# A change to a kernel

A Trainium2 kernel in Tile. Each change is traced through the code before it is run; then its result is given, and at the end why.

## The inputs

From the reference program:

~~~python
kernel_name = 'mk_gnn_resnorm_d1_gnn_r16_4ca5b6'
~~~

The reference program's inputs, by name, type and shape:

~~~text
x: float32 [3125, 768]
src: int32 [53125]
dst: int32 [53125]
edge_type_3: int32 [53125]
L0_gnn_W1: float32 [3, 768, 768]
L0_gnn_q1: float32 [768, 4]
L0_gnn_k1: float32 [768, 4]
L0_gnn_b1: float32 [768]
L0_gnn_W2: float32 [3, 768, 768]
L0_gnn_q2: float32 [768, 1]
L0_gnn_k2: float32 [768, 1]
L0_gnn_b2: float32 [768]
~~~

## The kernel

This version passes the check below. Parts that the changes do not touch are left out, as marked.

~~~python
from bisect import bisect_right
from contextlib import ExitStack
import concourse.bass as bass
import concourse.tile as tile
from concourse import mybir
from concourse._compat import with_exitstack
from concourse.masks import make_identity
F32 = mybir.dt.float32
F32R = mybir.dt.float32r
F16 = mybir.dt.float16
BF = mybir.dt.bfloat16
I32 = mybir.dt.int32
AF = mybir.ActivationFunctionType
ALU = mybir.AluOpType
AX = mybir.AxisListType
ENG = mybir.EngineType
PSUM = bass.MemoryType.PSUM
DRAM = bass.MemoryType.DRAM
P = 128
NEG_SLOPE = 0.2
EPS = 1e-16
LN_EPS = 1e-5
BIG = float(2**100)
NOWHERE = 1 << 13
GRP = 8
class Counted:
    def __init__(self, engine):
        self.engine, self.cycles, self.done = engine, 0, []
    def add(self, i, to, moving):
        n = 1
        for k in to.shape[1:]:
            n *= k
        if moving.dtype == F32:
            n *= 4
            if to.shape[0] <= 32:
                n //= 4
        self.cycles += max(n, 64)
        self.done.append((self.cycles, i.ins.name))
        return i
    def matmul(self, to, weights, moving, **more):
        return self.add(self.engine.matmul(to, weights, moving, **more), to, moving)
    def transpose(self, to, a, unit):
        return self.add(self.engine.transpose(to, a, unit), to, a)
    def before(self, cycles):
        i = bisect_right(self.done, (cycles, "~"))
        return self.done[i - 1][1] if i else None
def _index(ap):
    return bass.IndirectOffsetOnAxis(ap=ap, axis=0)
SL = 17
CAP = SL * P
SLF = 14
FRONT = 256
BACK = CAP + P + 256
WINDOW = ((0,), (0,), (0,), (0, 1), (0, 1), (1,), (1,), (1,), (1, 2), (1, 2), (2,), (2,), (2, 3), (2, 3), (3,), (3,),
          (3,))
NARROW = ((0,), (0, 1), (0, 1), (1, 2), (1, 2), (2,), (2, 3), (3,), (3, 4), (3, 4), (4, 5), (4, 5), (5, 6), (5, 6),
# ... lines 57 to 68 stand in the diff
          "warm": (9, 6),
          "w2": 17.05}
STEPS3 = {"f": -13,
          "marks": -5,
          "q": (-12, -6.4, -3.5, -2),
          "s": (1.9, 2.2, 2.3, 2.4, 5.6, 5.7, 9.5),
          "round": 0.9,
          "r": (16.7, 16.7, 16.72, 17.3, 17.5, 17.6, 17.55, 21.4, 18.96, 21.5),
          "t": (25.6, 25.7, 27.5),
          "d": ((34, 36, 3), (36.4, 39.4, 6), (39.8, 41.2, 3)),
          "y": (41.3, 45, 45.1, 46, 46.1),
          "x": 48}
@with_exitstack
def kernel_body(
    ctx: ExitStack,
    tc: tile.TileContext,
    x: bass.AP,
    x_t: bass.AP,
    w1_t: bass.AP,
    src: bass.AP,
    dst: bass.AP,
    etype: bass.AP,
    layers,
    out: bass.AP,
):
    nc = tc.nc
    N, D = x.shape
    R = layers[0]["W"].shape[0]
    E = src.shape[0]
    NB = (N + P - 1) // P
    NP = NB * P
    DT = D // P
    HALF = D // 2
    l1, l2 = layers
    H1 = l1["H"]
    F1 = D // H1
    EP = 125
    ET = E // EP
    assert EP * ET == E and D % P == 0 and H1 == 4 and l2["H"] == 1 and R == 3
    RW = D + 4
    HW = RW // 2
    EARLY = 6
    GB = NB - 4
    NX = 14
    CW = F1 + 1
    LL = FRONT + E + BACK
    NK = (NB - 1) * SL + SLF
    V, S, G, T = nc.vector, nc.scalar, nc.gpsimd, Counted(nc.tensor)
    OOB = float(1 << 20)
    dram = ctx.enter_context(tc.tile_pool(name="fdram", bufs=1, space=DRAM))
    keep = ctx.enter_context(tc.tile_pool(name="keep", bufs=1))
    first_rows = {0: 0, 1: 1, 2: 2}
    ed_d = dram.tile([4, LL], F32, name="ed_d")
    dr_d = dram.tile([1, LL], BF, name="dr_d")
    tab1 = dram.tile([NP * R, RW], F32, name="ftab1")
    tab2 = dram.tile([NP * R, RW], F32, name="ftab2")
    xb_d = dram.tile([NP + P, D], F32, name="xb_d")
    q1_d = dram.tile([NP + P, H1 * R * 3], BF, name="q1_d")
    w2_d = dram.tile([R * DT * P, 2 * D], F32, name="w2_d")
    ident = keep.tile([P, P], F32, name="fident")
    make_identity(nc, ident)
    row = keep.tile([P, P], F32, name="frow")
    G.iota(row, pattern=[[1, P]], base=0, channel_multiplier=0, allow_small_or_imprecise_dtypes=True)
    col = keep.tile([P, 1], F32, name="fcol")
    G.iota(col, pattern=[[0, 1]], base=0, channel_multiplier=1, allow_small_or_imprecise_dtypes=True)
# ... lines 134 to 155 left out
    PIECES1 = [(0, i * HW, HW) for i in range(4)] + [(1, 0, HW), (1, HW, WB - HW)]
    PIECES2 = [(i * HW, min(HW, 2 * (D + R) - i * HW)) for i in range(4)]
# ... lines 158 to 166 left out
    class Buffers:
# ... lines 168 to 177 left out
        def free(self, *key):
            self.spare.append(self.at.pop(key))
            self.go()
        def go(self):
            while self.waiting and (self.spare or self.waiting[0][0] == "x"):
                kind, i = key = self.waiting.pop(0)
                if kind == "x":
                    x_load(i, share[6 + 2 * i])
                    continue
                self.at[key] = self.spare.pop(0)
                if kind == "W":
# ... lines 189 to 196 left out
    def x_split(b, to):
        xt[b] = to
        raw = xs.pop(b).rearrange("p (t n) -> p t n", t=DT)
        S.copy(to[:, 0], raw)
        V.tensor_sub(to[:, 1], raw, to[:, 0].bitcast(F32))
    def prepare(work, pools, wide, half):
# ... lines 203 to 221 left out
        V.tensor_scalar(dB, di, BIG, None, op0=ALU.mult)
# ... lines 223 to 233 left out
        V.scalar_tensor_tensor(rx, si, float(R), ti, op0=ALU.mult, op1=ALU.add)
# ... lines 235 to 270 left out
    def times(to, a, parts):
        n = 0
        for i, hl in enumerate(parts):
# ... lines 274 to 280 left out
    def weights_kq(buf, work, psum, kqr, kqs, split, piece, rows_out, more):
# ... lines 282 to 290 left out
        def turn(m):
# ... lines 292 to 301 left out
            for c in range(2):
                i = 2 * m + c
                hi, lo = (w[:, :, :F1] for w in heads(t + c, r))
                own = buf["W", i].rearrange("p (h f) -> p h f", h=H1)
                S.copy(hi, own)
                (V if i % 3 == 2 else G).tensor_sub(lo, own, hi.bitcast(F32))
                buf.free("W", i)
            for i in range(2):
# ... lines 310 to 316 left out
                S.copy(to[0], raw)
# ... lines 318 to 322 left out
        def product(m):
            r, t = divmod(2 * m, DT)
            pk = psum.tile([P, 512], F32, name="bank", bufs=2)[:, :2 * P]
            times(pk, kqs, parts.pop(m))
            sm = work.tile([P, 2 * P], F32, name="sm", bufs=2)
            S.copy(sm[:16], pk[:16, :2 * P])
            prod[m] = r, t, sm
        def place(r, t, sm):
# ... lines 331 to 338 left out
            for a, (hi, lo) in ((w[:, :, :H1], [m[:, t:t + 2, o * RW + F1:(o + 1) * RW:CW] for m in weights[k]]),
# ... lines 340 to 342 left out
        def placed(m):
            place(*prod.pop(m))
        warm(STEPS2["warm"][0])
        turn(0)
        turn(1)
        product(0)
        warm(STEPS2["warm"][1])
        turn(2)
        product(1)
        warm(STEPS2["warm"][1])
# ... lines 353 to 358 left out
        for r in range(1, R):
            m = 3 * r
            for j in range(4):
                piece()
                rows_out(1)
                if j < 3:
                    turn(m + j)
# ... lines 366 to 437 left out
    def q_load(b, to):
        a_st[b]["q"] = to
        nc.sync.dma_start(to, a_st[b].pop("at"))
    def feature_rows(t):
        if t < H1:
            return [(0, t * F1, P)]
        o = P - (F1 - P)
        return [(0, (2 * (t - H1)) * F1 + P, F1 - P), (o, (2 * (t - H1) + 1) * F1 + P, F1 - P)]
# ... lines 446 to 469 left out
    def d_row(o, q, b, p, po):
        S.copy(o[:, :HW], po[:, :HW])
        to = tab1[b * P * R:(b + 1) * P * R, :].rearrange("(p r) f -> p r f", r=R)
        nc.sync.dma_start(to[:, p // 2, p % 2 * HW:(p % 2 + 1) * HW], o[:, :HW])
        if p == len(PIECES1) - 1:
            q1s = q.tile([P, H1 * R, 3], BF, name="q1s", bufs=2)
            split3([q1s[:, :, i] for i in range(3)], po[:, HW:HW + H1 * R], q, [P, H1 * R])
            nc.sync.dma_start(q1_d[b * P:(b + 1) * P, :], q1s.rearrange("p k s -> p (k s)"))
    def stretches(rows, at_, a, e):
        i = a
        while i < e:
            c = at_(i) % len(rows)
            k, c = rows[c]
            n = 1
            while i + n < e and rows[at_(i + n) % len(rows)][0] is k and rows[at_(i + n) % len(rows)][1] == c + n:
# ... lines 485 to 487 left out
    def phase1(pre, work, psum, left, due, more):
        st = a_st
# ... lines 490 to 492 left out
        outs = [share[i][:, c * HW:(c + 1) * HW] for i in range(3) for c in range(2)]
        def a_index(b):
            s = st[b]
# ... lines 496 to 500 left out
        def a_index2(b):
            pT = st[b]["pi"]
            c = SL
            V.tensor_scalar(dl[:, b, :], pT[:, c:2 * c], 1.0 / BIG, n_all[:, b:b + 1], op0=ALU.mult,
                            op1=ALU.subtract)
            inv = work.tile([P, SL], F32, name="inv", bufs=2)
            V.tensor_scalar(inv, dl[:, b, :], float(P), OOB, op0=ALU.is_ge, op1=ALU.mult)
# ... lines 508 to 513 left out
        def c_next(b):
            nx, dw = c_st.pop(b)
# ... lines 516 to 519 left out
            V.tensor_scalar(m, nx, 1.0 / BIG, lim, op0=ALU.mult, op1=ALU.min)
            own = work.tile([P, 1], F32, name="own", bufs=2)
            V.tensor_scalar(own, m, BIG, None, op0=ALU.mult)
            V.tensor_scalar(dw[:k], dw[:k], own[:k], 0.0, op0=ALU.is_lt, op1=ALU.add, accum_out=counts[:k, 0:1])
            line = work.tile([32, 32], F32, name="line", bufs=1)
# ... lines 525 to 551 left out
        def a_q(b):
            s = st[b]
# ... lines 554 to 558 left out
        def a_oh(b):
            s = st[b]
# ... lines 561 to 564 left out
        def a_q2(b):
            s = st[b]
# ... lines 567 to 573 left out
        def a_q3(b):
            s = st[b]
# ... lines 576 to 579 left out
            for c in range(2):
                n = min(hs, SL - c * hs)
                V.tensor_tensor(tq[:, c * hs:c * hs + n],
                                pq[:, c, :n * nq].rearrange("p (j h k) -> p j h k", j=n, h=H1),
                                s["oh"][:, c * hs:c * hs + n, None, :].to_broadcast([P, n, H1, R * 3]), op=ALU.mult)
            V.tensor_reduce(pall[:, b], tq, AX.X, ALU.add)
        spare = {NB - 2: dict(name="kq2", bufs=1), NB - 1: dict(name="w2hl", bufs=1)}
        def d_load(b):
            n = {GB + 1: 8, GB + 2: 6}.get(b, 7 if b % 2 else None)
            x_load(b, work.tile([P, D], F32, name="xr", bufs=1) if n is None else share[n])
# ... lines 590 to 612 left out
        def w_split(i):
            w = w2.pop(i)
            r, t = divmod(i, DT)
            if r < WHOLE:
                hl = work.tile([P, 2, D], F32R, name="w2hl", bufs=1)
                S.copy(hl[:, 0, :], w)
                V.tensor_sub(hl[:, 1, :], w, hl[:, 0, :].bitcast(F32))
            for s in range(2):
                j = work.tile([P, D], BF, name="w2j", bufs=1)
                V.scalar_tensor_tensor(j, w, 1.0, kq2[:, s, :], op0=ALU.mult, op1=ALU.mult,
# ... lines 623 to 631 left out
        def when(n, f, *a):
            ev.setdefault(n, []).append((f, a))
# ... lines 634 to 636 left out
        for b in range(NB):
# ... lines 638 to 650 left out
            for n, f in zip(k, (s_load1, q_at, q_load1, a_q, a_oh, a_q2, a_q3)):
# ... lines 652 to 663 left out
        for p, (r, f, n) in enumerate(((0, 0, HW), (0, HW, D - HW), (1, 0, HW), (1, HW, D - HW))):
# ... lines 665 to 667 left out
        for n in range(2, max(max(ev), 6 * NB) + 1):
# ... lines 669 to 673 left out
            while len(due) > (n < 6 * NB - EARLY - 1):
                d_row(outs[len(outs_used) % len(outs)], work, *due.pop(0))
# ... lines 676 to 681 left out
    def phase2(work, psum):
        bias1 = work.tile([P, F1], F32, name="fbias1", bufs=1)
        def bias_load():
            for h in range(H1):
                nc.sync.dma_start(bias1[32 * h:32 * h + 32],
                                  l1["b"][None, h * F1:(h + 1) * F1].to_broadcast([32, F1]))
# ... lines 688 to 697 left out
        st = {}
        blk = {}
# ... lines 700 to 712 left out
            return [(j, WINDOW[j][0]) for j in r] + [(j, WINDOW[j][1]) for j in r if len(WINDOW[j]) > 1]
        def f_load(b, u):
            a, e = part(b, u)
            f = st["f", b, u] = exbuf.tile([H1 * (SL - CUT), 3 * P + 1], F32, name="f", bufs=2)
            nc.sync.dma_start(f[:H1 * (e - a)], at(ed_d, 3, a * P - P - 1, [[P, e - a], [0, H1], [1, 3 * P + 1]],
                                                   start(b, regs)))
        def alpha(b, u):
            if u == 0:
                st["a", b] = work.tile([P, SL, H1], F32, name="a", bufs=2)
            a = st["a", b]
            i, e = (0, CUT + 1) if u == 0 else (CUT + 1, slots(b))
            for i_, e_, g in stretches(ring, lambda j: base(b) + j, i, e):
                key = g.rearrange("p n (h f) -> p n h f", h=H1)[:, :, :, F1]
                V.tensor_add(a[:, i_:e_], pall[:, b, i_:e_], key)
                V.memset(key, 1.0)
            V.scalar_tensor_tensor(als[b % 2][:, 1 + i:1 + e], a[:, i:e], NEG_SLOPE, a[:, i:e], op0=ALU.mult, op1=ALU.max)
        def turn(b, u):
            a, e = part(b, u)
            n = H1 * (e - a)
            pa = st["pa", b, u] = psum.tile([P, 512], F32, name=f"pa{u}", bufs=1)
            for c in range(3):
                T.transpose(pa[:n, c * P:(c + 1) * P],
                            als[b % 2][:, a + c:e + c].rearrange("p j h -> p (j h)"), ident)
        def scan(b, u):
            a, e_ = part(b, u)
            n = H1 * (e_ - a)
            pa, f = st["pa", b, u], st.pop(("f", b, u))[:n]
            F = work.tile([H1 * (SL - CUT), 3 * P], F32, name="F", bufs=1)[:n]
            V.tensor_tensor_scan(F, f[:, 0:3 * P], pa[:n, :3 * P], -3e38, op0=ALU.add, op1=ALU.max)
            B = work.tile([H1 * (SL - CUT), 2 * P], F32, name="B", bufs=1)[:n]
            V.tensor_tensor_scan(B[:, ::-1], f[:, P + 1:3 * P + 1][:, ::-1], F[:, P:3 * P][:, ::-1], -3e38,
                                 op0=ALU.add, op1=ALU.max)
            e = st["e", b, u] = work.tile([H1 * (SL - CUT), P], F32, name="e", bufs=2)[:n]
            V.tensor_sub(e, pa[:n, P:2 * P], B[:, :P])
            S.activation(e, e, AF.Exp)
        def back(b, u):
            e = st.pop(("e", b, u))
            n = e.shape[0]
            T.transpose(st["pa", b, u][:, 3 * P:3 * P + n], e, ident[:n, :n])
        def marks(b):
            o = st["marks", b] = work.tile([P, 24, 32], F32, name="marks", bufs=1)
            n = 0
            for u in range(2):
                at_ = places(b, u)
                i = 0
                while i < len(at_):
                    e, (j, t) = i, at_[i]
                    while e < len(at_) and at_[e] == (j + e - i, t):
                        e += 1
                    V.tensor_tensor(o[:, n + i:n + e, :], row[:, None, 32 * t:32 * t + 32].to_broadcast([P, e - i, 32]),
                                    dl[:, b, j:j + e - i, None].to_broadcast([P, e - i, 32]), op=ALU.is_equal)
                    i = e
                n += len(at_)
        def weigh(b, u):
            a, e_ = part(b, u)
            n = H1 * (e_ - a)
            sel = st["sel", b, u] = work.tile([P, 13, H1, 32], F32, name="sel", bufs=2)
            p = st.pop(("pa", b, u))[:, 3 * P:3 * P + n].rearrange("p (j h) -> p j h", h=H1)
            at_ = places(b, u)
            off = u * len(places(b, 0))
            i = 0
            while i < len(at_):
                e, j = i, at_[i][0]
                while e < len(at_) and at_[e][0] == j + e - i:
                    e += 1
# ... lines 778 to 791 stand in the diff
                    acc[c] = psum.tile([P, 512], F32, name=f"acc{c}", bufs=1)
                last = [x for x in every if x[1] == t][-1]
                for h in range(H1):
                    i_ = T.matmul(acc[c][32 * h:32 * h + 32, t % 2 * CW:(t % 2 + 1) * CW], sel[:, mine.index((j, t)), h, :],
                                  row_at(base(b) + j)[:, h * CW:(h + 1) * CW], start=((j, t) == own[0]),
                                  stop=((j, t) == last), skip_group_check=True)
                    tc.declare_no_dep(i_.ins, landed[b, j], reason="the ones of this slot wait for its rows")
        first_row = work.tile([P, NB], F32, name="first_row", bufs=1)
        moved = work.tile([P, NB], F32, name="moved", bufs=1)
        to2, part2 = (pall[:, c * 7:(c + 1) * 7].rearrange("p b j h -> p (b j h)")[:, :NB * SL].rearrange(
            "p (b j) -> p b j", b=NB) for c in range(2))
        def moves():
            V.tensor_scalar(first_row, n_all[:, :NB], float(R), None, op0=ALU.mult)
            V.tensor_sub(moved[:, 1:], first_row[:, :NB - 1], first_row[:, 1:])
            V.tensor_single_scalar(moved[:, 1:], moved[:, 1:], float(P * R), op=ALU.add)
            V.tensor_copy(to2, ridx)
        def move(b):
            V.tensor_scalar(part2, ridx, first_row[:, b:b + 1], moved[:, b:b + 1], op0=ALU.is_ge, op1=ALU.mult)
            V.tensor_add(to2, to2, part2)
            if b == NB - 1:
# ... lines 812 to 828 stand in the diff
            S.activation(s["ey"], s["y"][:, :, :F1], AF.Exp)
        def busy(n):
            po = banks[0]
            for _ in range(n):
                T.matmul(po[:, :P], ident, ident, start=True, stop=True)
        def turned(s, c):
            for t in range(4):
                T.transpose(s["pt"][:, c, t * P:(t + 1) * P], s["y"][:, t, c * P:(c + 1) * P], ident)
        def high_parts(s, c):
            hT = s["hT"].rearrange("p s t (w i) -> p s t w i", i=32)
            pt = s["pt"][:, c].rearrange("p (w h i) -> p h w i", h=H1, i=32)
            if c == 0:
                S.copy(hT[:, 0, :H1], pt)
                return
            for u in range(2):
                p = slice(64 * u, 64 * u + 64)
                S.copy(hT[p, 0, H1:], pt[p, u::2])
        def low_parts(s, c):
            hT = s["hT"].rearrange("p s t (w i) -> p s t w i", i=32)
            pt = s["pt"][:, c].rearrange("p (w h i) -> p h w i", h=H1, i=32)
            if c == 0:
                V.tensor_sub(hT[:, 1, :H1], pt, hT[:, 0, :H1].bitcast(F32))
                return
            for u in range(2):
                p = slice(64 * u, 64 * u + 64)
                V.tensor_sub(hT[p, 1, H1:], pt[p, u::2], hT[p, 0, H1:].bitcast(F32))
        def e_h(b):
            s = blk[b]
            V.tensor_scalar(s["ey"], s["ey"], 1.0, -1.0, op0=ALU.min, op1=ALU.add)
            y, ey = s["y"], s["ey"]
            V.scalar_tensor_tensor(y[:, :, F1:], y[:, :, P:F1], 0.0, ey[:, :, P:], op0=ALU.max, op1=ALU.add)
            V.scalar_tensor_tensor(y[:, :, :F1], y[:, :, :F1], 0.0, ey, op0=ALU.max, op1=ALU.add)
        def h_row(b):
            s = blk[b]
            s["rows"] = tab2[b * P * R:(b + 1) * P * R, :].rearrange("(n r) f -> n r f", r=R)
            to = s["rows"][:, WHOLE, :D].rearrange("(w i) (h f) -> h i w f", i=32, h=H1)
            for h in range(H1):
                nc.sync.dma_start(to[h], s["y"][32 * h:32 * h + 32, :, :F1])
        def e_t(b):
            s = blk[b]
            s["pt"] = psum.tile([P, 2, 512], F32, name="pt", bufs=1)
            s["hT"] = work.tile([P, 2, DT, P], F32R, name="hT", bufs=2)
            for c in range(2):
                turned(s, c)
        def e_s(b):
            for c in range(2):
                high_parts(blk[b], c)
        def e_s2(b):
            for c in range(2):
                low_parts(blk[b], c)
        def d_products(b):
            s = blk[b]
            hT = s["hT"]
            for p, (f, n) in enumerate(PIECES2):
                po = s["po", p] = banks[p % 2]
                i = 0
                for t in range(DT):
                    for k, w in ((0, 0), (0, 1), (1, 0)):
                        T.matmul(po[:, :n], hT[:, k, t, :], weights[0][w][:, t, f:f + n], start=(i == 0),
                                 stop=(i == 3 * DT - 1))
                        i += 1
                        yield
        def d_part(b):
            s = blk[b]
            if "parts" not in s:
                s["parts"] = d_products(b)
            next(s["parts"])
        def d_row(b, p):
            s = blk[b]
            po = s["po", p]
            r, c = divmod(p, 2)
            n = HW if c == 0 else D + 1 - HW
            S.copy(rows[r][:, c * HW:c * HW + n], po[:, :n])
            if c == 1:
                nc.sync.dma_start(s["rows"][:, r, :], rows[r])
        def d_tail(b, p):
            s = blk[b]
            po = s.pop(("po", p))
            n = D + 1 - HW
            if p == 1:
                t = tails[b % 2]
                V.tensor_copy(t[:, 0:1], po[:, n:n + 1])
                V.tensor_copy(q2f[:, b, 0:2], po[:, n + 1:n + 3])
                nc.sync.dma_start(s["rows"][:, WHOLE, D:], t)
            if p == 3:
                V.tensor_copy(q2f[:, b, 2:3], po[:, n:n + 1])
        ev = []
        def when(k, f, *a):
            ev.append((k, len(ev), f, a))
        when(10, bias_load)
        late = 15
        when(base(late), moves)
        for i in range(NB - 1):
            when(base(late) + STEPS2["move"] + i * (NB - 1 - late) * SL / (NB - 2), move, i + 1)
        when(NK + 1, moved_all)
# ... lines 924 to 945 stand in the diff
            when(base(NB - 1) + STEPS2["w2"] + 0.3 * i, w2_load, i)
        for k, _, f, a in sorted(ev, key=lambda e: e[:2]):
            f(*a)
    def x_load3(b):
        nc.sync.dma_start(xbs[b % len(xbs)], nodes(b, xb_d))
    def phase3(work, psum):
        w2 = w2_rows()
        rows = [w.bitcast(F32).rearrange("p t w -> p (t w)").rearrange("p (n f) -> p n f", f=RW) for w in weights[0]]
        ring = [(t, i) for t in rows for i in range(DT * WA // RW)]
        ring += [(extra, i) for i in range(-(-DT * D // RW), NX)] + [(shared, i) for i in range(len(xbs), 9)]
        spare_rows = work.tile([P, 4, RW], F32, name="spare_rows", bufs=1)
        ring += [(spare_rows, i) for i in range(4)]
        als = [work.tile([P, SL + 3], F32, name=f"al2_{i}", bufs=1) for i in range(2)]
        for t in als:
            V.memset(t, 0.0)
        blk = {b: {} for b in range(NB)}
        st = {}
        stored = []
        landed = {}
        one = work.tile([P, P], F32, name="one", bufs=1)
        V.memset(one, 1.0)
        def places(b):
            w = [list(x) for x in NARROW[:slots(b)]]
            w[-1] += range(w[-1][-1] + 1, 8)
            return [(j, x[0]) for j, x in enumerate(w)] + [(j, t) for j, x in enumerate(w) for t in x[1:]]
        def runs(b):
            o = places(b)
            a = 0
            while a < len(o):
                e, (j, t) = a, o[a]
                while e < len(o) and o[e] == (j + e - a, t):
                    e += 1
                yield a, e, j, t
                a = e
        def turns(b):
            o = [[x for x in sorted(places(b)) if x[1] // 2 == t] for t in range(4)]
            return [[x[i] for x in o if i < len(x)] for i in range(max(map(len, o)))]
        def row_at(k):
            t, i = ring[k % len(ring)]
            return t[:, i, :]
        near = work.tile([P, NB, SL], F32, name="near", bufs=1)
        V.tensor_single_scalar(near, dl, 255.0, op=ALU.min)
        whole = work.tile([P, 2, NB, SL], F32, name="whole", bufs=1)
        V.tensor_scalar(whole[:, 0], rel, float(WHOLE), 256.0, op0=ALU.is_equal, op1=ALU.mult)
        V.tensor_scalar(whole[:, 1], whole[:, 0], -1.0, 256.0, op0=ALU.mult, op1=ALU.add)
        for u in range(2):
            V.tensor_add(whole[:, u], whole[:, u], near)
        n_places = max(len(places(b)) for b in range(2))
        code = work.tile([P, NB, n_places], F32, name="code", bufs=1)
        for g, b in ((slice(0, 1), 0), (slice(1, NB), 1)):
            for a, e, j, t in runs(b):
                V.tensor_single_scalar(code[:, g, a:e], whole[:, t % 2, g, j:j + e - a], -16.0 * t, op=ALU.add)
        wide = [min(x[0], 6) for x in NARROW]
        asked = work.tile([P, NB, SL], F32, name="asked", bufs=1)
        V.scalar_tensor_tensor(asked, rel, 256.0, near, op0=ALU.mult, op1=ALU.add)
        for j in range(SL):
            if wide[j]:
                V.tensor_single_scalar(asked[:, :, j], asked[:, :, j], -16.0 * wide[j], op=ALU.add)
        span = 32 + 16 * (8 - wide[SLF - 1] - 2)
        node = work.tile([P, R, span], F32, name="node", bufs=1)
        for r in range(R):
            V.tensor_single_scalar(node[:, r], row[:, :span], 256.0 * r, op=ALU.add)
        bank = psum.tile([P, 512], F32, name="bc", bufs=1)
        wanted = bank[:, 448:480]
# ... lines 1010 to 1014 left out
        V.tensor_single_scalar(hi, hi, 16, op=ALU.bitwise_and)
# ... lines 1016 to 1041 left out
        def a_q3(b, a, e):
# ... lines 1043 to 1046 left out
            for j in range(a, e):
# ... lines 1048 to 1050 left out
                V.scalar_tensor_tensor(junk, node[:, :, :n], asked[:, b, j:j + 1], q[:, :, n0:n0 + n],
                                       op0=ALU.is_equal, op1=ALU.mult, accum_out=s["qe"][:, j:j + 1])
        def a_alpha(b):
# ... lines 1054 to 1060 left out
            V.scalar_tensor_tensor(al[:, 1:SL + 1], a, NEG_SLOPE, a, op0=ALU.mult, op1=ALU.max)
# ... lines 1062 to 1081 left out
        def marks(b):
            n = len(places(b))
            o = blk[b]["marks"] = work.tile([P, 32, 32], F32, name="marks", bufs=2)
            V.tensor_tensor(o[:, :n], wanted[:, None, :].to_broadcast([P, n, 32]),
                            code[:, b, :n, None].to_broadcast([P, n, 32]), op=ALU.is_equal)
        def weigh(b):
            o = blk[b]["marks"]
            p = blk[b]["pa"][:, 3 * P:3 * P + SL]
            at_ = places(b)
            a = 0
            while a < len(at_):
                e, j = a, at_[a][0]
                while e < len(at_) and at_[e][0] == j + e - a:
                    e += 1
                u = o[:, a:e]
                V.tensor_tensor(u, u, p[:, j:j + e - a, None].to_broadcast([P, e - a, 32]), op=ALU.mult)
                a = e
        def sums(b, i):
            s = blk[b]
            if i == 0:
                s["acc"] = [psum.tile([P, 2, 512], F32, name=f"acc{u}", bufs=1) for u in range(2)]
            at_ = places(b)
            for o in turns(b)[i:i + 1]:
                for c in range(2):
                    for j, w in o:
                        u = w % 2
                        t = w // 2
                        own = [x for x in sorted(at_) if x[1] == w]
                        m = T.matmul(s["acc"][u][32 * t:32 * t + 32, c, :HALF + 2 * c], s["marks"][:, at_.index((j, w)), :],
                                     row_at(base(b) + j)[:, c * HALF:][:, :HALF + 2 * c], start=((j, w) == own[0]),
                                     stop=((j, w) == own[-1]))
                        tc.declare_no_dep(m.ins, landed[b, j], reason="the scores of this slot wait for its rows")
        def r_own(b, c):
# ... lines 1115 to 1117 left out
            S.activation(s["A"][:, c], s["acc"][0][:, c, :HALF], AF.Identity, scale=half[:, 1:2])
        def r_other(b, c):
            s = blk[b]
            V.scalar_tensor_tensor(s["A"][:, c], s["acc"][1][:, c, :HALF], half[:, 0:1], s["A"][:, c],
                                   op0=ALU.mult, op1=ALU.add)
        def r_zc(b):
            s = blk[b]
            s["z"] = work.tile([P, 2], F32, name="z", bufs=2)
            for u in range(2):
                V.tensor_copy(s["z"][:, u:u + 1], s["acc"][u][:, 1, HALF + 1:HALF + 2])
# ... lines 1128 to 1131 left out
        def r_z2(b):
            s = blk[b]
            z = s["zz"] = work.tile([P, 2], F32, name="zz", bufs=2)
            V.tensor_scalar(z[:, 0:1], bank[:, 384:385], EPS, None, op0=ALU.add)
            V.scalar_tensor_tensor(z[:, 1:2], z[:, 0:1], LN_EPS, z[:, 0:1], op0=ALU.mult, op1=ALU.mult)
# ... lines 1137 to 1139 left out
        def r_plus(b, u):
            y = blk[b]["y"].rearrange("p (c f) -> p c f", c=2)
            V.scalar_tensor_tensor(y, blk[b]["acc"][u][:, :, :HALF], half[:, u:u + 1], y, op0=ALU.mult, op1=ALU.add)
# ... lines 1143 to 1150 left out
        def r_high(b, c):
# ... lines 1152 to 1155 left out
            S.copy(halves(s["AT"][:, f]), halves(s["pt"][:, f])[:, :, ::-1, :])
        def d_part(b):
# ... lines 1158 to 1169 left out
        def windows():
            lim = work.tile([P, 2, SL], F32, name="lim", bufs=1)
            for j in range(SL):
                assert {w // 2 for w in NARROW[j]} <= set(WINDOW[j])
# ... lines 1174 to 1190 left out
        def e_y(b):
            s = blk[b]
            V.tensor_add(s["y"], s["D"][:, :D], s["y"])
        def e_n(b):
# ... lines 1195 to 1201 left out
            s["sd"] = work.tile([P, 1], F32, name="sd", bufs=2)
            V.tensor_add(s["sd"], s["mv"][:, 1:2], s["zz"][:, 1:2])
        def e_sd(b):
            sd = blk[b]["sd"]
            S.activation(sd, sd, AF.Sqrt)
# ... lines 1207 to 1210 left out
        def e_low(b):
            s = blk[b]
            sd = s["sd"]
            V.reciprocal(sd, sd)
            s["low"] = work.tile([P, 1], F32, name="low", bufs=2)
            V.scalar_tensor_tensor(s["low"], s["mv"][:, 0:1], -1.0, sd, op0=ALU.mult, op1=ALU.mult)
        def e_out(b):
            s = blk[b]
            y = s["y"]
            if b < NB - 1:
                S.activation(y, y, AF.Identity, bias=s["low"], scale=s["sd"])
            else:
                S.activation(y[:, :HALF], y[:, :HALF], AF.Identity, bias=s["low"], scale=s["sd"])
                V.tensor_scalar(y[:, HALF:], y[:, HALF:], s["sd"], s["low"], op0=ALU.mult, op1=ALU.add)
# ... lines 1225 to 1236 left out
        def when(k, f, *a):
            ev.append((k, len(ev), f, a))
        for b in range(NB):
            e = base(b) + slots(b)
            t = STEPS3
            for i, (k, f, m) in enumerate(zip(t["q"], (a_q, a_q2, a_q3, a_q3), ((), (), (0, 9), (9, SL)))):
                when(max(e + k, 0.05 + 0.05 * i + 1.5 * b), f, b, *m)
            when(max(e + t["f"], 0.2 + 1.5 * b), f_load, b)
            when(max(e + t["marks"], 0.5 + 1.5 * b), marks, b)
            for k, f in zip(t["s"], (a_alpha, a_turn, a_scan, a_exp, a_back, weigh)):
                when(e + k, f, b)
            for i in range(8):
                when(e + t["s"][6] + i * t["round"], sums, b, i)
            for k, f, *c in zip(t["r"], (r_own, r_own, r_zc, r_z, r_z2, r_x, r_other, r_other, r_plus, r_plus),
                                (0, 1, (), (), (), (), 0, 1, 1, 0)):
                when(e + k, f, b, *(x for x in c if x != ()))
            for c in range(2):
                for k, f in zip(t["t"], (r_turn, r_high)):
                    when(e + k + c * 0.01, f, b, c)
            n = 0
            for i, o, m in t["d"]:
                for j in range(m):
                    when(e + i + (o - i) * j / m, d_part, b)
                    n += 1
            assert n == 2 * DT
            for k, f in zip(t["y"], (e_y, e_n, e_sd, e_low, e_out)):
# ... lines 1263 to 1267 left out
        for k, _, f, a in sorted(ev, key=lambda e: e[:2]):
            f(*a)
    with tc.manual_schedule():
        with tc.tile_pool(name="share", bufs=1) as pool:
# ... lines 1272 to 1276 left out
            with tc.tile_pool(name="wbuf", bufs=1) as wbuf:
                weights[0] = [wbuf.tile([P, DT, WA], F32R, name=f"wa{s}") for s in "HL"]
                with tc.tile_pool(name="wrest", bufs=1) as wrest, tc.tile_pool(name="pre", bufs=1) as pre:
# ... lines 1280 to 1295 left out
                    ) as psum:
# ... lines 1297 to 1302 left out
                        outs = [share[i][:, c * HW:(c + 1) * HW] for i in (6, 8) for c in range(2)]
                        shown = []
                        def rows_out(n):
                            while len(due) > n:
                                d_row(outs[len(shown) % 4], work, *due.pop(0))
# ... lines 1308 to 1317 left out
                with tc.tile_pool(name="exbuf", bufs=1) as exbuf:
                    extra = exbuf.tile([P, NX, RW], F32, name="extra")
                    with tc.tile_pool(name="work2", bufs=1) as work, tc.tile_pool(
                        name="psum2", bufs=1, space=PSUM
                    ) as psum:
# ... lines 1323 to 1338 left out
):
# ... lines 1340 to 1349 left out
    assert EP * ET == E and D % P == 0
    NS = (E + NB * P) // P + 1
    NSP = (NS + GRP - 1) // GRP * GRP
    GG, GJ = 17, 25
    assert GG * GJ == ET
    dram = ctx.enter_context(tc.tile_pool(name="dram", bufs=1, space=DRAM))
    const = ctx.enter_context(tc.tile_pool(name="const", bufs=1))
# ... lines 1357 to 1369 left out
    first = const.tile([P, NS], F32, name="first")
# ... lines 1371 to 1373 left out
    def load_weights(ly):
        H = ly["H"]
# ... lines 1376 to 1386 left out
    def attention_weights(ly, w, kq, work, psum):
        H = ly["H"]
        for r in range(R):
            for t in range(DT):
                wT = work.tile([P, DT, P], F32, name="wT")
                for g in range(2):
# ... lines 1393 to 1395 left out
                    nc.scalar.copy(wT[:, 3 * g:3 * g + 3, :].rearrange("p a b -> p (a b)"), pt[:, :3 * P])
# ... lines 1397 to 1400 left out
                nc.scalar.copy(w[:, t, r, :, HALF:HALF + H], pk[:, :2 * H].rearrange("p (s h) -> p s h", s=2))
    def table_rows(ly, work):
        H = ly["H"]
# ... lines 1404 to 1408 left out
    def dense(ly, block, w, rows, tab, qtab, work, psum, before=None):
        H = ly["H"]
        F = D // H
        CW = HALF + H
        RW = D + 2 * H
# ... lines 1414 to 1416 left out
        for b in range(NB):
# ... lines 1418 to 1420 left out
            xb = ahead.pop(0)
            xT = work.tile([P, DT, P], F32, name="xT", bufs=2)
            for g in range(2):
# ... lines 1424 to 1426 left out
                nc.scalar.copy(xT[:, 3 * g:3 * g + 3, :].rearrange("p a b -> p (a b)"), pt[:, :3 * P])
            qt = work.tile([P, R, 4], F32, name="qt", bufs=2)
            for r in range(R):
                o = rows[n_rows % 3]
                n_rows += 1
                for c in range(2):
# ... lines 1433 to 1442 left out
                    nc.scalar.copy(to, feats)
                    if c == 0:
                        nc.scalar.copy(o[:, RW - H:RW], po[:, HALF:CW])
                    else:
                        got = po[:, HALF:CW]
                        nc.scalar.copy(qt[:, r, :], got if H == 4 else got.to_broadcast([P, 4]))
                nc.sync.dma_start(tab[r * NP + b * P:r * NP + (b + 1) * P, :], o)
            nc.sync.dma_start(qtab.rearrange("(r n) h -> n r h", r=R)[b * P:(b + 1) * P], qt)
    def count_edges(prep):
# ... lines 1452 to 1461 left out
        blk = prep.tile([EP, ET], I32, name="blk")
        nc.vector.tensor_single_scalar(blk, dsti, 7, op=ALU.logical_shift_right)
        erec = prep.tile([EP, ET, 4], I32, name="erec")
        nc.vector.memset(erec[:, :, 3:4], 0)
        nc.vector.scalar_tensor_tensor(erec[:, :, 0], eti, float(NP), srci, op0=ALU.mult, op1=ALU.add)
        nc.vector.scalar_tensor_tensor(erec[:, :, 1], eti, float(NP), dsti, op0=ALU.mult, op1=ALU.add)
        nc.vector.scalar_tensor_tensor(erec[:, :, 2], blk, -float(P), dsti, op0=ALU.mult, op1=ALU.add)
# ... lines 1469 to 1486 left out
    def place_edges(prep, psum, erec, oh, s, cnt, below, ones):
# ... lines 1488 to 1500 left out
        nc.vector.tensor_scalar(base, start[:EP, :NB], float(P), -1.0, op0=ALU.mult, op1=ALU.add)
# ... lines 1502 to 1513 left out
        nc.vector.scalar_tensor_tensor(to, lo, float(NS), hi, op0=ALU.mult, op1=ALU.add)
# ... lines 1515 to 1529 left out
        nc.vector.memset(first, 0.0)
        nc.vector.memset(last, 0.0)
        for b in range(NB):
            at, end = start[:, b:b + 1], start[:, b + 1:b + 2]
            nc.vector.scalar_tensor_tensor(sb, ks, at, sb, op0=ALU.is_ge, op1=ALU.add)
            nc.vector.scalar_tensor_tensor(first, ks, at, first, op0=ALU.is_equal, op1=ALU.add)
            nc.vector.scalar_tensor_tensor(last, ks1, end, last, op0=ALU.is_equal, op1=ALU.add)
        nc.vector.tensor_scalar(first, first, -4.0 * BIG, None, op0=ALU.mult)
        nc.vector.tensor_scalar(last, last, -float(NOWHERE), float(NOWHERE), op0=ALU.mult, op1=ALU.add)
        nc.vector.scalar_tensor_tensor(last, sb, float(P), last, op0=ALU.mult, op1=ALU.add)
        nc.vector.tensor_scalar(dest, last, col, None, op0=ALU.add)
        return scattered
    def read_slots(prep, psum, scattered):
        i = nc.gpsimd.dma_start(rec, rec_d.rearrange("(p k) c -> p k c", k=NS))
        whole = mybir.DependencyInfo(mybir.DependencyClass.Sync, mybir.DependencyReason.DATA)
        for j in scattered:
            tc.add_manual_dep(i.ins, j.name, whole, reason="every record is in place")
# ... lines 1547 to 1557 left out
    def edges(ly, tab, qtab, agg, work, psum):
        H = ly["H"]
        F = D // H
        RW = D + 2 * H
        AW = D + H if H > 1 else RW
        m_old = work.tile([P, H], F32, name="m", bufs=6)
        nc.vector.memset(m_old, 0.0)
        acc = work.tile([P, AW], F32, name="acc", bufs=5)
        nc.vector.memset(acc, 0.0)
        state = {"m": m_old, "acc": acc}
        st = {}
        def load(k):
            if k % GRP == 0:
                st["drow"] = work.tile([P, GRP, P], BF, name="drow", bufs=3)
                nc.sync.dma_start(st["drow"], drow_d[k:k + GRP, :][None, :, :].to_broadcast([P, GRP, P]))
# ... lines 1573 to 1576 left out
            st[k] = {"g": g, "q": q, "drow": st["drow"][:, k % GRP, :]}
        def scores(k):
            s = st[k]
            al = work.tile([P, H], F32, name="al", bufs=7)
            nc.vector.tensor_add(al, s["g"][:, RW - H:RW], s["q"][:, :H])
            nc.vector.scalar_tensor_tensor(al, al, NEG_SLOPE, al, op0=ALU.mult, op1=ALU.max)
# ... lines 1583 to 1585 left out
            nc.vector.tensor_scalar(pen, s["drow"], col, -BIG, op0=ALU.not_equal, op1=ALU.mult)
            sel = work.tile([P, P], F32, name="sel", bufs=7)
            nc.vector.tensor_scalar(sel, row, dl[:, k:k + 1], None, op0=ALU.is_equal)
            s.update(al=al, sT=sT, pen=pen, sel=sel)
        def by_node(k):
            s = st[k]
# ... lines 1592 to 1598 left out
        def maxima(k):
            s = st[k]
# ... lines 1601 to 1603 left out
            f = first[:, k:k + 1]
# ... lines 1605 to 1611 left out
        def by_edge(k):
            s = st[k]
# ... lines 1614 to 1616 left out
        def weights(k):
            s = st[k]
# ... lines 1619 to 1623 left out
            for h in range(H):
                nc.scalar.activation(sw[:, h, :], s["sel"], AF.Copy, scale=p[:, h:h + 1])
            s.update(sw=sw)
        def sums(k):
            s = st[k]
            po = psum.tile([P, 2, 512], F32, name="po", bufs=2)
            if H == 1:
                c = RW // 2
                for i in range(2):
                    nc.tensor.matmul(po[:, i, :c], s["sw"][:, 0, :], s["g"][:, i * c:(i + 1) * c],
                                     start=True, stop=True)
            else:
                c = F + 1
                for h in range(H):
                    j = h % 2
                    nc.tensor.matmul(po[:, h // 2, j * c:(j + 1) * c], s["sw"][:, h, :],
                                     s["g"][:, h * c:(h + 1) * c], start=(j == 0), stop=(j == 1),
                                     skip_group_check=True)
            s.update(po=po)
        def gather_up(k):
            s = st[k]
            acc = work.tile([P, AW], F32, name="acc", bufs=5)
            old = state["acc"]
            if H == 1:
                nc.vector.scalar_tensor_tensor(
                    acc.rearrange("p (c f) -> p c f", c=2), old.rearrange("p (c f) -> p c f", c=2), s["sc"],
                    s["po"][:, :, :AW // 2], op0=ALU.mult, op1=ALU.add)
            else:
                c = F + 1
                for h in range(H):
                    nc.vector.scalar_tensor_tensor(
                        acc[:, h * c:(h + 1) * c], old[:, h * c:(h + 1) * c], s["sc"][:, h:h + 1],
                        s["po"][:, h // 2, (h % 2) * c:(h % 2 + 1) * c], op0=ALU.mult, op1=ALU.add)
            state["acc"] = acc
            s.update(acc=acc)
        def store(k):
            i = nc.gpsimd.indirect_dma_start(out=agg, out_offset=_index(dest[:, k:k + 1]), in_=st.pop(k)["acc"],
                                             in_offset=None, bounds_check=NP - 1, oob_is_err=False)
            if k < NS - stages[-1][1]:
                tc.declare_no_dep(i.ins, group=ly["name"], reason="each block is stored once")
            tc.add_to_no_dep_group(ly["name"], i.ins)
        stages = [(load, 0), (scores, 3), (by_node, 4), (maxima, 5), (by_edge, 6), (weights, 7), (sums, 8),
# ... lines 1666 to 1671 left out
    def per_node(ly, n, a, plus, work):
        H = ly["H"]
        F = D // H
        rz = work.tile([P, H], F32, name="rz", bufs=3)
        a3 = a[:, :H * (F + 1)].rearrange("p (h f) -> p h f", h=H)
        nc.vector.tensor_scalar(rz[:n], a3[:n, :, F], EPS, None, op0=ALU.add)
        nc.vector.reciprocal(rz[:n], rz[:n])
        y = work.tile([P, D], F32, name="y", bufs=3)
        for h in range(H):
            f = slice(h * F, (h + 1) * F)
            nc.vector.scalar_tensor_tensor(y[:n, f], a3[:n, h, :F], rz[:n, h:h + 1], plus[:n, f],
                                           op0=ALU.mult, op1=ALU.add)
# ... lines 1684 to 1689 left out
    def tables(n, ly):
        RW = D + 2 * ly["H"]
        AW = D + ly["H"] if ly["H"] > 1 else RW
# ... lines 1693 to 1697 left out
    with tc.tile_pool(name="prep", bufs=1) as prep, tc.tile_pool(name="dwork", bufs=2) as work, tc.tile_pool(
        name="dpsum", bufs=2, space=PSUM
    ) as psum:
        tail = prep.tile([P, D], F32, name="tail")
        nc.vector.memset(tail, 0.0)
        def x_block(b):
            n = min(P, N - b * P)
            t = work.tile([P, D], F32, name="xb", bufs=4) if n == P else tail
# ... lines 1706 to 1715 left out
    with tc.tile_pool(name="ework", bufs=2) as work, tc.tile_pool(name="epsum", bufs=2, space=PSUM) as psum:
        w2, kq2 = load_weights(l2)
        edges(l1, tab1, qtab1, agg1, work, psum)
    with tc.tile_pool(name="dwork2", bufs=2) as work, tc.tile_pool(name="dpsum2", bufs=2, space=PSUM) as psum:
        bias1 = spread_bias(l1, work)
        def h_block(b):
# ... lines 1722 to 1724 left out
            y = per_node(l1, n, a, bias1, work)
# ... lines 1726 to 1736 left out
    with tc.tile_pool(name="ework2", bufs=2) as work, tc.tile_pool(name="epsum2", bufs=2, space=PSUM) as psum:
        edges(l2, tab2, qtab2, agg2, work, psum)
    with tc.tile_pool(name="fwork", bufs=3) as work:
        bias2 = spread_bias(l2, work)
        for b in range(NB):
# ... lines 1742 to 1753 left out
            sd = work.tile([P, 1], F32, name="sd")
            nc.vector.tensor_scalar(sd[:n], mv[:n, 1:2], LN_EPS, None, op0=ALU.add)
            nc.scalar.activation(sd[:n], sd[:n], AF.Sqrt)
            nc.vector.reciprocal(sd[:n], sd[:n])
            low = work.tile([P, 1], F32, name="low")
            nc.vector.scalar_tensor_tensor(low[:n], mv[:n, 0:1], -1.0, sd[:n], op0=ALU.mult, op1=ALU.mult)
            o = work.tile([P, D], F32, name="o")
            nc.scalar.activation(o[:n], y[:n], AF.Identity, bias=low[:n], scale=sd[:n])
            nc.scalar.dma_start(out[b * P:b * P + n, :], o[:n])
_INS = ["x", "src", "dst", "edge_type_3"] + [f"L0_gnn_{n}{i}" for i in (1, 2) for n in ("W", "q", "k", "b")]
def kernel(**inputs):
# ... lines 1765 to 1776 left out
    for name in _INS + list(laid):
        a = _np.ascontiguousarray(laid[name] if name in laid else inputs[name])
        arrays[f"in_{name}_dram"] = a
        args[name] = nc.dram_tensor(f"in_{name}_dram", a.shape, _mybir.dt.from_np(a.dtype), kind="ExternalInput").ap()
    o = nc.dram_tensor("out_0_dram", tuple(inputs["x"].shape), F32, kind="ExternalOutput").ap()
    layers = [
        {**{n: args[f"L0_gnn_{n}{i}"] for n in ("W", "q", "k", "b")}, "H": int(inputs[f"L0_gnn_q{i}"].shape[1]),
         "name": f"sums{i}"}
# ... lines 1785 to 1796 left out
~~~

## The check

Each version is built for the chip and then run in the instruction-level simulator with its race detector on. The run must end, and the outputs must be finite and agree with the reference within bounds. A version can fail by a data race, a semaphore race, a deadlock, NaN or inf, wrong values, a read of memory that it has not written, or a refusal by the build. The simulator fills memory that was never written with NaN and refuses most reads of bytes that still belong to an earlier tile. Tile gives a tile its slot at its first write; tiles of one tag take their slots in the order in which the code first writes them, while other ready work may be reordered; a deadlock over slots is found when the kernel is built.

## Change 1, to the kernel above

~~~diff
--- before.py
+++ after.py
@@ -57,12 +57,16 @@
           (6, 7), (6, 7), (7,))
 WHOLE = 2
 CUT = 8
-STEPS2 = {"first": (8.4, 9, 9.05, 11.3, 11.35, 17.4),
-          "second": (16.35, 17.5, 17.55, 19.8, 19.85, 25.9),
+ORDER2 = ((8.5, "sd" * 8 + "t" + "sd" * 5 + "d" * 5 + "b" + "d" * 18),
+          (17.4, "sd" * 7 + "t" + "sd" * 3 + "d" * 10 + "b" + "d" * 16))
+STEP2 = 0.09
+LATER2 = 8
+def keys2(kind):
+    return [[k + STEP2 * i for i, c in enumerate(o) if c == kind] for k, o in ORDER2]
+STEPS2 = {"alpha": (8.4, 16.35),
           "f": (-4, 5),
           "marks": 3,
-          "h": (26.1, 26.15, 34.6, 34.7, 38.7, 38.8, 38.85),
-          "d": ((43.2, 45.2, 20), (45.5, 47, 16), (51.7, 53.7, 20), (54, 55.5, 16)),
+          "h": (25.95, 28.42, 28.45, 34.6, 34.7, 38.8, 38.85, 38.9),
           "copy": 0.1,
           "tail": 1,
           "move": 3.3,
@@ -778,14 +782,14 @@
                 V.tensor_tensor(sel[:, i:e], st["marks", b][:, off + i:off + e, None, :].to_broadcast([P, e - i, H1, 32]),
                                 p[:, j - a:j - a + e - i, :, None].to_broadcast([P, e - i, H1, 32]), op=ALU.mult)
                 i = e
-        def sums(b, u):
-            if u == 0:
+        def sums(b, u, n):
+            if u == 0 and n == 0:
                 blk[b] = {"acc": [None, None]}
             acc = blk[b]["acc"]
             every = sorted(places(b, 0)) + sorted(places(b, 1))
             mine = places(b, u)
-            sel = st.pop(("sel", b, u))
-            for j, t in sorted(mine):
+            sel = st["sel", b, u]
+            for j, t in sorted(mine)[n:n + 1]:
                 c = t // 2
                 own = [x for x in every if x[1] // 2 == c]
                 if (j, t) == own[0]:
@@ -812,17 +816,17 @@
                 V.tensor_scalar(rfirst, to2[:, :len(first_rows)], NP * R - 1, None, op0=ALU.min)
         def moved_all():
             V.tensor_copy(ridx, to2)
-        def e_y(b):
-            s = blk[b]
-            acc = [a[:, :HW].rearrange("p (w f) -> p w f", w=2) for a in s["acc"]]
-            rz = work.tile([P, 2, 2], F32, name="rz", bufs=2)
-            for c in range(2):
-                V.tensor_scalar(rz[:, c], acc[c][:, :, F1], EPS, None, op0=ALU.add)
+        def e_y(b, c):
+            s = blk[b]
+            acc = s["acc"][c][:, :HW].rearrange("p (w f) -> p w f", w=2)
+            rz = work.tile([P, 2], F32, name="rz", bufs=2)
+            V.tensor_scalar(rz, acc[:, :, F1], EPS, None, op0=ALU.add)
             V.reciprocal(rz, rz)
-            y = s["y"] = work.tile([P, 4, 2 * P], F32, name="y", bufs=1)
-            for w in range(4):
-                V.scalar_tensor_tensor(y[:, w, :F1], acc[w // 2][:, w % 2, :F1], rz[:, w // 2, w % 2:w % 2 + 1],
-                                       bias1, op0=ALU.mult, op1=ALU.add)
+            if c == 0:
+                s["y"] = work.tile([P, 4, 2 * P], F32, name="y", bufs=1)
+            for w in range(2):
+                V.scalar_tensor_tensor(s["y"][:, 2 * c + w, :F1], acc[:, w, :F1], rz[:, w:w + 1], bias1, op0=ALU.mult,
+                                       op1=ALU.add)
         def e_x(b):
             s = blk[b]
             s["ey"] = work.tile([P, 4, F1], F32, name="ey", bufs=1)
@@ -924,22 +928,22 @@
         for b in range(NB):
             at_0 = base(b + 1) - SL
             when(max(at_0 + STEPS2["marks"], 0.5), marks, b)
-            for u, name in enumerate(("first", "second")):
+            for u in range(2):
                 when(max(at_0 + STEPS2["f"][u], 0.1 + 0.1 * u), f_load, b, u)
-                for d, f in zip(STEPS2[name], (alpha, turn, scan, back, weigh, sums)):
-                    when(max(at_0 + d, d) if b == 0 and u == 0 and f is not sums else at_0 + d, f, b, u)
-            for d, f in zip(STEPS2["h"], (e_y, e_x, e_h, h_row, e_t, e_s, e_s2)):
-                when(at_0 + d, f, b)
-            n = 0
-            for i, (a, e, m) in enumerate(STEPS2["d"]):
-                for j in range(m):
-                    when(at_0 + a + (e - a) * j / m, d_part, b)
-                    n += 1
-                    for p in range(4):
-                        if n == 18 * (p + 1):
-                            when(at_0 + a + (e - a) * j / m + STEPS2["copy"], d_row, b, p)
-                            when(at_0 + a + (e - a) * j / m + STEPS2["tail"], d_tail, b, p)
-            assert n == 72
+                turn_at, back_at = (keys2(c)[u][0] for c in "tb")
+                for d, f in ((STEPS2["alpha"][u], alpha), (turn_at, turn), (turn_at + 0.01, scan), (back_at, back),
+                             (back_at + 0.01, weigh)):
+                    when(max(at_0 + d, d) if b == 0 and u == 0 else at_0 + d, f, b, u)
+                for n, d in enumerate(keys2("s")[1 - u]):
+                    when(at_0 + d + SL * u, sums, b, u, n)
+            for d, (f, *c) in zip(STEPS2["h"], ((e_y, 0), (e_y, 1), (e_x,), (e_h,), (h_row,), (e_t,), (e_s,), (e_s2,))):
+                when(at_0 + d, f, b, *c)
+            at_ = [k + 2 * SL + SL * i for i in range(2) for h in keys2("d") for k in h][LATER2:LATER2 + 72]
+            for n, k in enumerate(at_):
+                when(at_0 + k, d_part, b)
+                if n % 18 == 17:
+                    when(at_0 + k + STEPS2["copy"], d_row, b, n // 18)
+                    when(at_0 + k + STEPS2["tail"], d_tail, b, n // 18)
         ev += [(k, -1, gather, (k,)) for k in range(NK)]
         ev += [(NK + 12, len(ev) + b, x_load3, (b,)) for b in range(len(xbs))]
         for i in range(D // 64):
~~~

### Trace

1. The diff, hunk by hunk.
 - Constants: `ORDER2`, `STEP2`, `LATER2` and `keys2` replace the key tuples "first", "second" and "d"; "h" goes from 7 to 8 keys; `"marks": 3` and "f" stay.
 - `sums(b, u, n)`: one (slot, window) pair per call. Touches PSUM tags acc0 and acc1 and SBUF tag sel; `st["sel", b, u]` is no longer popped.
 - `e_y(b, c)`: split by bank; `rz` becomes [P, 2]; y (bufs=1) is created at c == 0.
 - Event list: new keys for turn, scan, back, weigh, sums, d_part, d_row and d_tail. This moves accesses to pa0, pa1, marks, sel, acc, `banks` and hT.

2. Key tables. The first string has 16+1+10+5+1+18 = 51 characters, the second 14+1+6+10+1+16 = 48. "s": 13 and 10. "d": 36 and 36. "t": index 16 gives 9.94, index 14 gives 18.66. "b": index 32 gives 11.38, index 31 gives 17.4 + 2.79 = 20.19. So alpha/turn/scan/back/weigh lie at 8.4/9.94/9.95/11.38/11.39 for u=0 and 16.35/18.66/18.67/20.19/20.20 for u=1, relative to `at_0`, which grows by SL = 17 per block.

3. Do the sums calls cover every pair? WINDOW slots 0..7 give 8+2 = 10 pairs and slots 8..16 give 9+4 = 13. u=0 takes `keys2("s")[1]` (10 keys), u=1 takes `keys2("s")[0]` + 17 (13 keys). A short block gets an empty slice `[n:n+1]`, hence no matmul. The counts match. The bodies of `part` and `slots` are left out; `sel` with 13 places agrees.

4. Do accumulations interleave badly? `start=((j, t) == own[0])` occurs once per acc bank, per quadrant h, and the dense matmuls between them go to `banks`. The Trainium skill's PSUM page limits a first_mm clear to one bank and the quadrants written. acc0 and acc1 are therefore undisturbed.

5. Does e_y read finished sums? Bank 0's last pair is (9, 1), index 2 of sorted u=1: 25.5 + 0.36 = 25.86, before e_y(b, 0) at 25.95. Bank 1 ends with n=12 at 8.5 + 25·0.09 + 17 = 27.75, before e_y(b, 1) at 28.42. acc0 is claimed again at 34.4. Closed by those keys.

6. New e_y operands: acc view [P, 2, 193], `acc[:, :, F1]` is [P, 2] into rz [P, 2]; the scalar_tensor_tensor has one PSUM input (acc), while rz and bias1 are SBUF. Legal for VectorE. y: four windows are written, 2c+w = 0,1 then 2,3, all before e_x at 28.45. y(b+1) is first written at 42.95, after e_t(b) at 38.8.

7. Dense schedule. `at_` takes entries 8..79: 44.12 for n=0, n=17 at 46.1, n=35 at 52.84, n=36 at 53.02, n=53 at 54.73, n=54 at 54.82, n=71 at 60.85. Bank 0: piece 0 is copied at 46.2, piece 2 opens at 53.02. Bank 1: piece 1 is copied at 52.94 and its tail read at 53.84, piece 3 opens at 54.82. Piece 3's tail at 61.85 precedes the next block's piece 1 at 63.19. The next block's n=0 is at 61.12, past 60.85. hT(b) lives to 60.85 and its slot is taken at 72.8. Sound.

8. Gathered rows: row j is read by 17.4..19.11 or 25.5..27.75. The tightest reads compared with the old keys are slot 0 at 17.4 (old 17.4) and slot 8 at 25.68 (old 25.9). The ring's definition and the rows that w2_load fills are left out, so nothing is concluded from them. x_load3 at NK+12, relative key 29, comes after 27.75.

9. sel (bufs=2): writes at 11.39, 20.20, 28.39, 37.20; reads end at 19.11 and 27.75. The third write finds the first tile's reads done, the fourth the second's. pa0 and pa1 are claimed 17 apart and read until weigh. f tiles: f(b+1, 0) at 13 after scan(b, 0) at 9.95, f(b+1, 1) at 22 after scan(b, 1) at 18.67. Both tags close.

10. marks: `o = st["marks", b] = work.tile([P, 24, 32], F32, name="marks", bufs=1)`, first written by `V.tensor_tensor` in marks(b) at `at_0 + 3`. It is read by weigh(b, 0) and weigh(b, 1) through `st["marks", b]`. Does marks(b+1) come after weigh(b, 1)? marks(b+1) lies at 17 + 3 = 20.00. The removed "second" tuple had weigh at 19.85, ahead of 20. The new key is 20.20, behind it.

11. The same by real keys. Block 0 has at_0 = -3 if it holds SLF slots (phase3 treats block 0 apart): weigh(0, 1) at 17.20, marks(1) at 17.00. Block 1, at_0 = 14: weigh(1, 1) at 34.20, marks(2) at 34.00. The shift is the same for every block but the last, which has no successor. `sorted(ev, key=lambda e: e[:2])` thus writes marks(b+1) before weigh(b, 1).

12. What follows with one slot? marks(b+1) needs the slot at its first write; the slot is released only after every accessor of marks(b), and weigh(b, 1) is one. Both are VectorE instructions inside `with tc.manual_schedule()`, so VectorE's queue takes marks(b+1) first, and the Trainium skill's PSUM page calls that queue strict FIFO. The first write waits for the release, and the release waits for an instruction behind it on the same queue. Could weigh be pulled forward? Only if the scheduler departed from the written order, which the manual schedule argues against.

13. Weighing: pair counts, accumulation, bank reuse, y, sel, f and hT all close by key. The one tag that does not is marks, where weigh moved from 19.85 to 20.20 past an unchanged claim at 20.00 with bufs=1. It recurs from the first pair of blocks on. The forecast is a slot deadlock, found at build.

Verdict before the run: it deadlocks (chance of passing: 10 in 100).

### Result

The version deadlocked.

~~~text
DeadlockException: Deadlock detected!
Tile marks_6453 (needed by I-6454, InstTensorTensor from kernel.py::766) is waiting for a slot of tag 'marks' (without tag= or offset=, a tile's tag is its name) of pool 'work2' (bufs=1); all of that tag's slots are held by marks_6312.
Tile f_6572 (needed by I-6573, InstDMACopy from kernel.py::721) is waiting for a slot of tag 'f' (without tag= or offset=, a tile's tag is its name) of pool 'exbuf' (bufs=2); all of that tag's slots are held by f_6371, f_6473.
If the tiles on a line above must be live at the same time, raise bufs= for their tag or give some of them another tag.
  line 1791, in kernel: with _tile.TileContext(nc) as tc:
~~~

## Trying a fix

Steps 10 to 12 found it: marks_6453 is the next block's claim at 20.00, and marks_6312 awaits weigh(b, 1), now at 20.20 on the same VectorE queue. The line on f_6572 follows: f_6371 and f_6473 await scans behind that stalled write. Moving the claim past 20.20 keeps the new schedule.

~~~diff
--- before.py
+++ after.py
@@ -66,5 +66,5 @@
 STEPS2 = {"alpha": (8.4, 16.35),
           "f": (-4, 5),
-          "marks": 3,
+          "marks": 3.5,
           "h": (25.95, 28.42, 28.45, 34.6, 34.7, 38.8, 38.85, 38.9),
           "copy": 0.1,
~~~

marks(b+1) now comes at 17 + 3.5 = 20.50, after weigh(b, 1) at 20.20 and well before weigh(b+1, 0) at 28.39; block 0 still writes its marks before 11.39. No space is added and the mark values are unchanged. The f claims then follow their scans. The remaining risk is a second fault in left-out lines, above all the gathered rows and the w2 loads of the last block, whose readers moved too. Chance of passing: 85 in 100.

The patched version passed the check.

The run confirms the reordered claim, on the simulator and not on a chip, and the risks named for gathered rows and w2 loads did not show. The patch cures the fault for the check and keeps the whole change. It gives up 0.5 in key of the lead in the written order for every block's marks but block 0's, which stay at 0.5. A second slot of 'marks', untested, would take 3 KiB more per partition, and whether that fits is not shown.

## Why change 1 failed

A single slot can be written again only after the last reader of the tile in it, so where that reader and the next first write stand on one queue taken in written order, the reader must come first. The message gives the slot, and the keys under `tc.manual_schedule()` give the order. Before the change a margin of 0.15 protected these lines: `weigh` at 19.85 came ahead of the next `marks` at 20.00.

On a chip. The build stops while the instructions are being ordered, so no program exists and nothing reaches a chip.

The trace in hindsight. The forecast was right, by the real cause: steps 10 to 12 decided it.

Step 7 is false in "its slot is taken at 72.8": `e_t` writes pt only, and hT's first write is in `e_s`, at 38.85 + 34 = 72.85. It does not change the verdict.

Steps 3, 8 and 11 leaned on left-out bodies or a conditional base for block 0. The patched version, differing only in the marks key, settles the doubts of steps 3 and 8 for the check.

To carry over. When a change re-times the last reader of a tile with bufs=1 in a hand-ordered schedule, compare its new key with the next block's first write of that tag (here 20.20 against 17 + 3), even where that write's own key is untouched.
